# A change to a kernel

A Trainium2 kernel in Tile for eight cores. Each change is traced through the code before it is run; then its result is given, and at the end why.

## The inputs

From the reference program:

~~~python
kernel_name = 'mk_conv_seq_d2_conv_nchw128_r2_251faa'
~~~

The reference program's inputs, by name, type and shape, before any split over the cores:

~~~text
x: bfloat16 [8, 64, 64, 64]
L0_conv_k_td: bfloat16 [9, 64, 64]
L0_conv_k_dt: bfloat16 [9, 64, 64]
L0_conv_k_lr: bfloat16 [9, 64, 64]
L0_conv_k_rl: bfloat16 [9, 64, 64]
L1_conv_w_fc1: bfloat16 [16, 64]
L1_conv_ln1_w: bfloat16 [16]
L1_conv_ln1_b: bfloat16 [16]
L1_conv_w_fc2: bfloat16 [1600, 16]
L1_conv_ln2_w: bfloat16 [64]
L1_conv_ln2_b: bfloat16 [64]
L1_conv_w_expand: bfloat16 [256, 64]
L1_conv_w_shrink: bfloat16 [64, 256]
L1_conv_grn_gamma: bfloat16 [256]
L1_conv_grn_beta: bfloat16 [256]
~~~

## The kernel

This version passes the check below.

~~~python
import contextlib
from concourse import bass, mybir
from concourse.libnrt import PhysicalAddress, get_dma_mask_from_physical, logical_to_physical_core_id
from concourse.masks import make_identity
F32 = mybir.dt.float32
BF = mybir.dt.bfloat16
ALU = mybir.AluOpType
ACT = mybir.ActivationFunctionType
AX = mybir.AxisListType
CHUNKS = [(0, 256), (256, 256), (512, 512), (1024, 512), (1536, 512)]
def input_shard_spec():
    return {"x": (("core_a", "core_b", "hbm"), None, None, None)}
def route(src_rank, arm):
    base = arm.logical - arm.logical % 8
    s = logical_to_physical_core_id(base + src_rank, arm.node_id_4, trn_type="TRN2")
    d = logical_to_physical_core_id(base, arm.node_id_4, trn_type="TRN2")
    return get_dma_mask_from_physical(s, d), PhysicalAddress.from_phys(d, node_id=arm.node_id_4)
def kernel(tc, ins, outs):
    nc = tc.nc
    ins = {k: v[tuple(slice(None) for _ in v.shape)] for k, v in ins.items()}
    out = outs[0][tuple(slice(None) for _ in range(4))]
    x = ins["x"]
    xf = x.rearrange("b c h w -> (b c) (h w)")
    with tc.sbuf_pool(name="main", bufs=1) as P, contextlib.ExitStack() as scope:
        O = P.tile([128, 2048], BF, name="O")
        every = P.tile([128, 7 * 2048], BF, name="every")
        raw = P.tile([128, 4096], BF, name="raw")
        Y = P.tile([128, 64, 36], BF, name="Y")
        Z = P.tile([128, 68, 36], BF, name="Z")
        R = P.tile([128, 32, 64], BF, name="R")
        Q = P.tile([128, 2, 34, 36], BF, name="Q")
        W = {}
        kn = ["L0_conv_k_td", "L0_conv_k_dt", "L0_conv_k_lr", "L0_conv_k_rl"]
        for n in kn:
            W[n] = P.tile([128, 5, 128], BF, name="W" + n)
        def load_w(n, e0, e1):
            k = ins[n].rearrange("t i o -> i t o")
            w = W[n][:].rearrange("p d (e o) -> p (d e) o", e=2)
            e0.dma_start(out=w[0:64, 0:9, :], in_=k)
            e1.dma_start(out=w[64:128, 1:10, :], in_=k)
        def load_x(h0, h1, e0, e1):
            e0.dma_start(out=raw[64:128, h0 * 64:h1 * 64], in_=xf[:, h0 * 64:h1 * 64])
            e1.dma_start(out=raw[0:64, h0 * 64:h1 * 64 - 1], in_=xf[:, h0 * 64 + 1:h1 * 64])
        load_w(kn[0], nc.sync, nc.gpsimd)
        load_x(0, 8, nc.scalar, nc.sync)
        for n in kn:
            nc.vector.memset(W[n][0:64, 4, 64:128], 0.0)
            nc.vector.memset(W[n][64:128, 0, 0:64], 0.0)
        nc.vector.memset(Y[:, :, 0:2], 0.0)
        nc.vector.memset(Y[:, :, 34:36], 0.0)
        load_x(8, 64, nc.sync, nc.scalar)
        nc.gpsimd.memset(Z[:, 2:66, 0:2], 0.0)
        nc.gpsimd.memset(Z[:, 2:66, 34:36], 0.0)
        nc.gpsimd.memset(Z[:, 0:2, :], 0.0)
        nc.gpsimd.memset(Z[:, 66:68, :], 0.0)
        nc.gpsimd.memset(Q[:, :, 0, :], 0.0)
        nc.gpsimd.memset(Q[:, :, 33, :], 0.0)
        fc1 = P.tile([16, 128], BF, name="fc1")
        fst = P.tile([125, 13, 16], BF, name="fst")
        ln1 = P.tile([16, 2], BF, name="ln1")
        ln2 = P.tile([64, 2], BF, name="ln2")
        wex = P.tile([128, 2, 64], BF, name="wex")
        wsh = P.tile([64, 256], BF, name="wsh")
        grn = P.tile([128, 2, 2], BF, name="grn")
        load_w(kn[1], nc.sync, nc.sync)
        f2 = ins["L1_conv_w_fc2"]
        nc.sync.dma_start(out=fst[:, 0:12, :], in_=f2[0:1500].rearrange("(i p) r -> p i r", p=125))
        nc.sync.dma_start(out=fst[0:100, 12, :], in_=f2[1500:1600])
        nc.sync.dma_start(out=wex[:], in_=ins["L1_conv_w_expand"].rearrange("(g p) c -> p g c", p=128))
        nc.sync.dma_start(out=wsh[:], in_=ins["L1_conv_w_shrink"])
        for p in range(2):
            nc.sync.dma_start(out=fc1[:, 64 * p:64 * p + 64], in_=ins["L1_conv_w_fc1"])
        for i, n in enumerate(["L1_conv_ln1_w", "L1_conv_ln1_b"]):
            nc.sync.dma_start(out=ln1[:, i:i + 1], in_=ins[n].rearrange("(c a) -> c a", a=1))
        for i, n in enumerate(["L1_conv_ln2_w", "L1_conv_ln2_b"]):
            nc.sync.dma_start(out=ln2[:, i:i + 1], in_=ins[n].rearrange("(c a) -> c a", a=1))
        for i, n in enumerate(["L1_conv_grn_gamma", "L1_conv_grn_beta"]):
            nc.sync.dma_start(out=grn[:, i, :], in_=ins[n].rearrange("(g c) -> c g", g=2))
        for n in kn[2:]:
            load_w(n, nc.sync, nc.sync)
        ident = P.tile([128, 128], BF, name="ident")
        m32 = P.tile([128, 32], BF, name="m32")
        c16 = P.tile([16, 16], BF, name="c16")
        rep = P.tile([16, 128], BF, name="rep")
        selq = P.tile([128, 4], BF, name="selq")
        bmask = P.tile([128, 128], BF, name="bmask")
        b1m = P.tile([128, 128], BF, name="b1m")
        ones = P.tile([128, 128], F32, name="ones")
        mhalf = P.tile([128, 8], F32, name="mhalf")
        phalf = P.tile([128, 2], F32, name="phalf")
        f1c = P.tile([128, 128], F32, name="f1c")
        lnr = P.tile([128, 2], F32, name="lnr")
        fcr = P.tile([125, 13, 128], BF, name="fcr")
        Tp = P.tile([128, 64, 7, 7], BF, name="Tp")
        F = P.tile([128, 2, 3, 3, 128], BF, name="F")
        ln2f = P.tile([64, 1], F32, name="ln2f")
        mh = P.tile([64, 2, 128], BF, name="mh")
        weS = P.tile([64, 256], BF, name="weS")
        weT = P.tile([64, 256], BF, name="weT")
        weZ = P.tile([128, 2, 2, 256], BF, name="weZ")
        wsT = P.tile([128, 2, 128], BF, name="wsT")
        be = P.tile([128, 2], F32, name="be")
        bs = P.tile([128, 1], F32, name="bs")
        gam = P.tile([128, 2], F32, name="gam")
        warm = P.tile([128, 1], BF, name="warm")
        colsum = P.tile([128, 64], F32, name="colsum")
        psum01 = P.tile([128, 1], F32, name="psum01")
        make_identity(nc, ident[:])
        nc.gpsimd.tensor_add(m32[:], ident[:, 0:32], ident[:, 32:64])
        nc.gpsimd.tensor_add(m32[:], m32[:], ident[:, 64:96])
        nc.gpsimd.tensor_add(m32[:], m32[:], ident[:, 96:128])
        nc.gpsimd.tensor_scalar(c16[:], ident[0:16, 0:16], -1.0 / 16, 1.0 / 4096, ALU.add, ALU.mult)
        for t, v in ((selq, 0.0), (bmask, 0.0), (rep, 0.0), (ones, 1.0 / 64), (mhalf, -0.5), (phalf, 0.5), (f1c, 0.0), (fcr, 0.0), (Tp, 0.0), (F, 0.0), (weZ, 0.0)):
            nc.gpsimd.memset(t[:], v)
        for k in range(4):
            s = slice(32 * k, 32 * k + 32)
            nc.gpsimd.memset(selq[s, k:k + 1], 1.0 / 64)
            nc.gpsimd.memset(bmask[s, s], 1.0)
            nc.gpsimd.tensor_copy(rep[:, 32 * k:32 * k + 16], ident[0:16, 0:16])
        for h in range(2):
            nc.gpsimd.tensor_scalar(
                mh[:, h, :].rearrange("p (k c) -> p k c", c=32),
                ident[0:64, 32 * h:32 * h + 32].rearrange("p (k c) -> p k c", k=1).to_broadcast([64, 4, 32]), -1.0 / 64, None, ALU.add)
        def prep(PP):
            for k in range(4):
                nc.gpsimd.tensor_copy(fcr[:, 0:12, 32 * k:32 * k + 16], fst[:, 0:12, :])
                nc.gpsimd.tensor_copy(fcr[0:100, 12, 32 * k:32 * k + 16], fst[0:100, 12, :])
                yield
            t1 = PP.tile([128, 512], F32, name="t1", tag="t")
            nc.tensor.matmul(t1[:, 0:16], fc1[:], c16[:], start=True, stop=True)
            for k in range(4):
                nc.scalar.copy(f1c[:, 32 * k:32 * k + 16], t1[:, 0:16])
            yield
            t1b = PP.tile([128, 512], F32, name="t1b", tag="t")
            nc.tensor.matmul(t1b[:, 0:2], rep[:], ln1[:], start=True, stop=True)
            nc.scalar.copy(lnr[:], t1b[:, 0:2])
            yield
            nc.gpsimd.tensor_scalar(b1m[:], bmask[:], lnr[:, 1:2], None, ALU.mult)
            yield
            for k in range(4):
                tt = PP.tile([128, 512], F32, name="tt", tag="t")
                blocks = range(4 * k, min(4 * k + 4, 13))
                for j in blocks:
                    rows = 125 if j < 12 else 100
                    nc.tensor.matmul(tt[:, 125 * (j - 4 * k):125 * (j - 4 * k) + rows], fcr[0:rows, j, :], ident[0:rows, 0:rows], start=True, stop=True)
                    yield
                nch = 20 if k < 3 else 4
                nc.scalar.copy(Tp[:, 20 * k:20 * k + nch, 1:6, 1:6], tt[:, 0:25 * nch].rearrange("p (c a b) -> p c a b", a=5, b=5))
                yield
            for g in range(2):
                t2 = PP.tile([128, 512], F32, name="t2", tag="t")
                nc.tensor.matmul(t2[0:64, 0:128], wex[:, g, :], ident[:], start=True, stop=True)
                nc.scalar.copy(weT[:, 128 * g:128 * g + 128], t2[0:64, 0:128])
                yield
                t3 = PP.tile([128, 512], F32, name="t3", tag="t")
                nc.tensor.matmul(t3[:, 0:64], wsh[:, 128 * g:128 * g + 128], ident[0:64, 0:64], start=True, stop=True)
                nc.scalar.copy(wsT[:, g, 0:64], t3[:, 0:64])
                nc.scalar.copy(wsT[:, g, 64:128], t3[:, 0:64])
                yield
            nc.scalar.copy(ln2f[:], ln2[:, 0:1])
            nc.scalar.mul(weS[:], weT[:], ln2f[:])
            t4 = PP.tile([128, 512], F32, name="t4", tag="t")
            for g in range(2):
                nc.tensor.matmul(t4[:, g:g + 1], weT[:, 128 * g:128 * g + 128], ln2[:, 1:2], start=True, stop=True)
            nc.scalar.copy(be[:], t4[:, 0:2])
            nc.gpsimd.tensor_copy(gam[:], grn[:, 0, :])
            yield
            t5 = PP.tile([128, 512], F32, name="t5", tag="t")
            for g in range(2):
                nc.tensor.matmul(t5[:, 0:1], wsT[:, g, :], grn[:, 1, g:g + 1], start=(g == 0), stop=(g == 1))
            nc.scalar.copy(bs[:], t5[:, 0:1])
            yield
            for h in range(2):
                t6 = PP.tile([128, 512], F32, name="t6", tag="t")
                nc.tensor.matmul(t6[:, 0:256], mh[:, h, :], weS[:], start=True, stop=True)
                for k in range(4):
                    s = slice(32 * k, 32 * k + 32)
                    nc.scalar.copy(weZ[s, k & 1, h, :], t6[s, 0:256])
                    yield
            for k in range(4):
                ph, pw = k >> 1, k & 1
                s = slice(32 * k, 32 * k + 32)
                for dw in range(3):
                    for ow in range(2):
                        b = 2 * (dw - 1) + pw - ow + 2
                        if not 0 <= b <= 4:
                            continue
                        for h in range(2):
                            eng = nc.gpsimd.tensor_copy if h else nc.scalar.copy
                            for oh in range(2):
                                a = 2 * (0 - 1) + ph - oh + 2
                                eng(F[s, h, dw, :, 64 * oh + 32 * ow:64 * oh + 32 * ow + 32],
                                    Tp[s, 32 * h:32 * h + 32, a + 1:a + 6:2, b + 1].rearrange("p c d -> p d c"))
                        yield
            nc.scalar.activation(warm[:], be[:, 0:1], ACT.Gelu)
            yield
        hsq = P.tile([128, 1], F32, name="hsq")
        hv = P.tile([128, 1], F32, name="hv")
        hr = P.tile([128, 1], F32, name="hr")
        h1 = P.tile([128, 1], F32, name="h1")
        L0 = P.tile([128, 128], F32, name="L0")
        L = P.tile([128, 128], BF, name="L")
        wc = P.tile([128, 2, 3, 3, 128], BF, name="wc")
        G = P.tile([128, 2, 64, 64], BF, name="G")
        ss = P.tile([128, 2, 10], F32, name="ss")
        with tc.psum_pool(name="pv", bufs=1) as PV:
            hp = PV.tile([128, 16], F32, name="hp", tag="v")
            wps = PV.tile([128, 512], F32, name="wps", tag="rp")
            with tc.psum_pool(name="pscan", bufs=4) as PS, tc.psum_pool(name="pprep", bufs=2) as PP, tc.sbuf_pool(name="kscan", bufs=2) as KS:
                def keep(n, prev, reps=12):
                    nc.tensor.matmul(wps[:, 0:32 * reps], W[n][:, 2, :], prev[:, 2:34].rearrange("p (a m) -> p a m", a=1).to_broadcast([128, reps, 32]), start=True, stop=True)
                def junk(dep):
                    nc.tensor.matmul(wps[:], W[kn[3]][:, 2, :], Z[:, 2:18, 2:34], start=True, stop=True)
                def step(n, prev, new, cur, rev, acc=None):
                    ps = PS.tile([128, 32], F32, name="ps")
                    order = list(range(5))
                    if rev:
                        order = order[::-1]
                    for i, d in enumerate(order):
                        nc.tensor.matmul(ps[:], W[n][:, d, :], prev[:, d:d + 32], start=(i == 0), stop=(i == 4))
                    keep(n, prev)
                    kw = {} if acc is None else {"accum_out": acc}
                    nc.vector.scalar_tensor_tensor(out=new, in0=ps[:], scalar=0.0, in1=cur, op0=ALU.max, op1=ALU.add, **kw)
                def rawrow(h):
                    return raw[:, h * 64:h * 64 + 64:2]
                todo = prep(PP)
                nc.vector.tensor_copy(Y[:, 0, 2:34], rawrow(0))
                k = 0
                for h in range(1, 64):
                    step(kn[0], Y[:, h - 1, :], Y[:, h, 2:34], rawrow(h), k & 1)
                    k += 1
                    if h >= 36:
                        next(todo, None)
                def rephase(h):
                    q, m = h & 1, h >> 1
                    for pw in range(2):
                        dst = Z[64 * (1 - q):64 * (1 - q) + 64, 2 + pw:66:2, 2 + m]
                        src = Y[64 * (1 - pw):64 * (1 - pw) + 64, h, 2:34]
                        if pw == q:
                            nc.scalar.copy(dst, src)
                        else:
                            nc.gpsimd.tensor_copy(dst, src)
                rephase(63)
                for h in range(62, -1, -1):
                    step(kn[1], Y[:, h + 1, :], Y[:, h, 2:34], Y[:, h, 2:34], k & 1)
                    k += 1
                    rephase(h)
                cc = scope.enter_context(tc.collective(replica_groups=[list(range(8))], shared_outs=[every[:]], sems=len(CHUNKS)))
                for w in range(1, 64):
                    step(kn[2], Z[:, 1 + w, :], Z[:, 2 + w, 2:34], Z[:, 2 + w, 2:34], k & 1)
                    k += 1
                    next(todo, None)
                for _ in todo:
                    pass
                Rv = R[:].rearrange("p (m e) w -> p e m w", e=2)
                def column(w):
                    if w >= 2:
                        j = KS.tile([128, 32], BF, name="j")
                        nc.scalar.activation(j[:], Z[:, 2 + w, 2:34], ACT.Copy, accum_out=colsum[:, w:w + 1])
                    for b in range(2):
                        for q in range(2):
                            hf = 1 - q
                            dst = Rv[64 * b:64 * b + 64, q, :, w]
                            src = Z[64 * hf:64 * hf + 64, 2 + w, 2 + 16 * b:18 + 16 * b]
                            if b == hf:
                                nc.scalar.copy(dst, src)
                            else:
                                nc.gpsimd.tensor_copy(dst, src)
                column(63)
                for w in range(62, -1, -1):
                    step(kn[3], Z[:, 3 + w, :], Z[:, 2 + w, 2:34], Z[:, 2 + w, 2:34], k & 1, colsum[:, w:w + 1] if w < 2 else None)
                    k += 1
                    if w == 1:
                        nc.vector.tensor_reduce(out=psum01[:], in_=colsum[:, 1:64], axis=AX.X, op=ALU.add)
                    if w >= 1:
                        column(w)
                    if w % 16 == 0:
                        for kb in range(4):
                            ph, pw = kb >> 1, kb & 1
                            for h in range(2):
                                s0 = 64 * (1 - ph) + 32 * h
                                nc.sync.dma_start(out=Q[32 * kb:32 * kb + 32, h, 1 + w // 2:9 + w // 2, :], in_=Z[s0:s0 + 32, 2 + w + pw:18 + w:2, :])
                column(0)
                for i, c in enumerate((psum01[:], colsum[:, 0:1])):
                    nc.tensor.matmul(hp[:, 0:1], f1c[:], c, start=(i == 0), stop=(i == 1))
                nc.scalar.activation(hsq[:], hp[:, 0:1], ACT.Square)
                nc.vector.tensor_scalar(h1[:], hp[:, 0:1], lnr[:, 0:1], None, ALU.mult)
                nc.vector.tensor_scalar(L0[:], bmask[:], h1[:], None, ALU.mult)
                nc.tensor.matmul(hp[:, 8:9], ones[:], hsq[:], start=True, stop=True)
                for i in range(6):
                    junk(hsq)
                nc.vector.tensor_scalar(hv[:], hp[:, 8:9], 1e-6, None, ALU.add)
                nc.gpsimd.tensor_tensor(hr[:], hv[:], mhalf[:, 0:1], ALU.pow)
                nc.vector.scalar_tensor_tensor(out=L[:], in0=L0[:], scalar=hr[:], in1=b1m[:], op0=ALU.mult, op1=ALU.add)
            with tc.psum_pool(name="pz", bufs=2) as PZ, tc.psum_pool(name="pe", bufs=2) as PE_, tc.sbuf_pool(name="wk", bufs=2) as K:
                mb = m32[:].rearrange("p (k c) -> p k c", k=1).to_broadcast([128, 12, 32])
                for h in range(2):
                    for dw in range(3):
                        i = 3 * h + dw
                        if i % 2 == 0:
                            kp = PE_.tile([128, 2, 512], F32, name="kp", tag="e")
                        nc.tensor.matmul(kp[:, i % 2, 0:384], L[:], F[:, h, dw].rearrange("p a b -> p (a b)"), start=True, stop=True)
                        nc.vector.tensor_mul(
                            wc[:, h, dw].rearrange("p a (k c) -> p (a k) c", c=32),
                            kp[:, i % 2, 0:384].rearrange("p (k c) -> p k c", c=32), mb)
                def conv(q, nw):
                    n = 32 * nw
                    z = PZ.tile([128, 2, 256], F32, name="z")
                    for h in range(2):
                        i = 0
                        for dw in range(3):
                            for dh in range(3):
                                nc.tensor.matmul(z[:, h, 0:n].rearrange("p (w m) -> p w m", m=32), wc[:, h, dw, dh, :],
                                                 Q[:, h, q + dw:q + dw + nw, 1 + dh:33 + dh], start=(i == 0), stop=(i == 8))
                                i += 1
                    sq = K.tile([128, 2, 256], BF, name="sq")
                    zc = K.tile([128, 2, 256], BF, name="zc")
                    nc.scalar.copy(zc[:, :, 0:n], z[:, :, 0:n])
                    nc.vector.tensor_mul(sq[:, :, 0:n], zc[:, :, 0:n], zc[:, :, 0:n])
                    nb = n // 128
                    v = PV.tile([128, 2, 8], F32, name="v", tag="v")
                    for i, t in ((1, zc), (0, sq)):
                        for b in range(nb):
                            for h in range(2):
                                nc.tensor.matmul(v[:, i, 4 * b:4 * b + 4], t[:, h, 128 * b:128 * b + 128], selq[:], start=(h == 0), stop=(h == 1))
                    u2 = K.tile([128, 8], F32, name="u2")
                    nc.scalar.activation(u2[:, 0:4 * nb], v[:, 1, 0:4 * nb], ACT.Square)
                    ve = K.tile([128, 8], F32, name="ve")
                    nc.vector.scalar_tensor_tensor(out=ve[:, 0:4 * nb], in0=v[:, 0, 0:4 * nb], scalar=1e-6, in1=u2[:, 0:4 * nb], op0=ALU.add, op1=ALU.subtract)
                    rs = K.tile([128, 8], BF, name="rs")
                    nc.vector.tensor_scalar(ve[:, 0:4 * nb], ve[:, 0:4 * nb], 1e-6, None, ALU.max)
                    nc.gpsimd.tensor_tensor(rs[:, 0:4 * nb], ve[:, 0:4 * nb], mhalf[:, 0:4 * nb], ALU.pow)
                    return q, nw, zc, rs
                def rest(q, nw, zc, rs, k, last):
                    n = 32 * nw
                    rp = PV.tile([128, 256], F32, name="rp", tag="rp")
                    for b in range(n // 128):
                        for j in range(4):
                            nc.tensor.matmul(rp[32 * j:32 * j + 32, 128 * b:128 * b + 128], rs[:, 4 * b + j:4 * b + j + 1].to_broadcast([128, 32]), ident[:], start=True, stop=True)
                    zn = K.tile([128, 2, 256], BF, name="zn")
                    nc.vector.tensor_mul(zn[:, :, 0:n], rp[:, 0:n].rearrange("p (h f) -> p h f", h=1).to_broadcast([128, 2, n]), zc[:, :, 0:n])
                    for g in range(2):
                        e = PE_.tile([128, 2, 512], F32, name="e", tag="e")
                        ev = e[:, :, 0:2 * n].rearrange("p h (m w e) -> p h e w m", e=2, w=nw)
                        for pw in range(2):
                            for h in range(2):
                                for ph in range(2):
                                    s = slice(64 * ph, 64 * ph + 64)
                                    nc.tensor.matmul(ev[:, ph, pw], weZ[s, pw, h, 128 * g:128 * g + 128], zn[s, h, 0:n], start=(h == 0), stop=(h == 1))
                        ws = slice(2 * q, 2 * q + 2 * nw)
                        gv = G[:, g, :, ws].rearrange("p (m e) w -> p e m w", e=2)
                        nc.scalar.activation(gv, e[:, :, 0:2 * n].rearrange("p e (m w) -> p e m w", w=2 * nw), ACT.Gelu, bias=be[:, g:g + 1])
                        jk = K.tile([128, 64, 16], BF, name="jk")
                        hs = 64 if g == 0 else 32
                        gw = G[:, g, 0:hs, ws]
                        nc.vector.tensor_tensor_reduce(out=jk[:, 0:hs, 0:2 * nw], in0=gw, in1=gw, scale=1.0, scalar=0.0, op0=ALU.mult, op1=ALU.add, accum_out=ss[:, g, k:k + 1])
                        if hs == 32:
                            nc.scalar.activation(jk[:, hs:64, 0:2 * nw], G[:, g, hs:64, ws], ACT.Square, accum_out=ss[:, g, 5 + k:6 + k])
                nc.gpsimd.memset(ss[:, 0, 5:10], 0.0)
                parts = [(28, 4), (20, 8), (12, 8), (4, 8), (0, 4)]
                pend = None
                for k, (q, nw) in enumerate(parts):
                    cur = conv(q, nw)
                    if pend is not None:
                        rest(*pend, k - 1, False)
                    pend = cur
                rest(*pend, 4, True)
                s2 = P.tile([128, 2], F32, name="s2")
                gx = P.tile([128, 2], F32, name="gx")
                gg = P.tile([128, 2], F32, name="gg")
                mn = P.tile([128, 1], F32, name="mn")
                rn = P.tile([128, 1], F32, name="rn")
                sc = P.tile([128, 2], F32, name="sc")
                wf = P.tile([128, 2, 64], BF, name="wf")
                nc.vector.tensor_reduce(out=s2[:], in_=ss[:], axis=AX.X, op=ALU.add)
                nc.gpsimd.tensor_tensor(gx[:], s2[:], phalf[:, 0:2], ALU.pow)
                nc.vector.tensor_add(mn[:], gx[:, 0:1], gx[:, 1:2])
                nc.vector.tensor_mul(gg[:], gx[:], gam[:])
                mp = PV.tile([128, 1], F32, name="mp", tag="v")
                nc.tensor.matmul(mp[:], ones[:], mn[:], start=True, stop=True)
                nc.vector.tensor_scalar(rn[:], mp[:], 0.25, 1e-6, ALU.mult, ALU.add)
                nc.vector.reciprocal(rn[:], rn[:])
                nc.vector.tensor_scalar(sc[:], gg[:], rn[:], 1.0, ALU.mult, ALU.add)
                for g in range(2):
                    nc.vector.tensor_scalar(wf[:, g, :], wsT[:, g, 0:64], sc[:, g:g + 1], None, ALU.mult)
        Gf = G[:].rearrange("p g h w -> p g (h w)")
        Rf = R[:].rearrange("p h w -> p (h w)")
        with tc.psum_pool(name="po", bufs=4) as PO:
            for j, (s0, n) in enumerate(CHUNKS):
                o = PO.tile([128, 512], F32, name="o")
                for b in range(2):
                    for g in range(2):
                        f0 = 2048 * b + s0
                        nc.tensor.matmul(o[64 * b:64 * b + 64, 0:n], wf[:, g, :], Gf[:, g, f0:f0 + n], start=(g == 0), stop=(g == 1))
                nc.vector.scalar_tensor_tensor(out=O[:, s0:s0 + n], in0=o[:, 0:n], scalar=bs[:], in1=Rf[:, s0:s0 + n], op0=ALU.add, op1=ALU.add)
        of = out.rearrange("r c h w -> r c (h w)")
        for arm in tc.SwitchCoreId([mybir.EngineType.Pool, mybir.EngineType.SP]):
            rank = arm.logical % 8
            if rank:
                mask, pa = route(rank, arm)
                for j, (s0, n) in enumerate(CHUNKS):
                    e0 = 7 * s0 + (rank - 1) * n
                    cc.remote_dma(every[:, e0:e0 + n], O[:, s0:s0 + n], remote_sem=cc.sems[j], pid=pa.pnc, routing_id=pa.rid, dma_engine_mask=mask)
            else:
                cc.wait_entry_barrier(synchronizes=[])
                inc = sum(bin(route(r, arm)[0]).count("1") for r in range(1, 8))
                for j, (s0, n) in enumerate(CHUNKS):
                    cc.wait_inc(cc.sems[j], inc, acquire=[every[:, 7 * s0:7 * (s0 + n)]])
                def own(j):
                    s0, n = CHUNKS[j]
                    for b in range(2):
                        nc.sync.dma_start(out=of[0, :, 2048 * b + s0:2048 * b + s0 + n], in_=O[64 * b:64 * b + 64, s0:s0 + n])
                def others(j):
                    s0, n = CHUNKS[j]
                    for b in range(2):
                        nc.sync.dma_start(
                            out=of[1:8, :, 2048 * b + s0:2048 * b + s0 + n].rearrange("r c f -> c r f"),
                            in_=every[64 * b:64 * b + 64, 7 * s0:7 * (s0 + n)].rearrange("p (r f) -> p r f", r=7))
                own(0)
                own(1)
                others(0)
                others(1)
                own(2)
                others(2)
                own(3)
                others(3)
                own(4)
                others(4)
~~~

## The check

Each version is built for the chip and then run in the instruction-level simulator with its race detector on. The run must end, and the outputs must be finite and agree with the reference within bounds. A version can fail by a data race, a semaphore race, a deadlock, NaN or inf, wrong values, a read of memory that it has not written, or a refusal by the build. The simulator fills memory that was never written with NaN and refuses most reads of bytes that still belong to an earlier tile. Tile gives a tile its slot at its first write; tiles of one tag take their slots in the order in which the code first writes them, while other ready work may be reordered; a deadlock over slots is found when the kernel is built.

## Change 1, to the kernel above

~~~diff
--- before.py
+++ after.py
@@ -103,6 +103,8 @@
         bs = P.tile([128, 1], F32, name="bs")
         gam = P.tile([128, 2], F32, name="gam")
         warm = P.tile([128, 1], BF, name="warm")
+        eps = P.tile([128, 1], F32, name="eps")
+        nc.gpsimd.memset(eps[:], 1e-6)
         colsum = P.tile([128, 64], F32, name="colsum")
         psum01 = P.tile([128, 1], F32, name="psum01")
         make_identity(nc, ident[:])
@@ -192,7 +194,7 @@
                                 eng(F[s, h, dw, :, 64 * oh + 32 * ow:64 * oh + 32 * ow + 32],
                                     Tp[s, 32 * h:32 * h + 32, a + 1:a + 6:2, b + 1].rearrange("p c d -> p d c"))
                         yield
-            nc.scalar.activation(warm[:], be[:, 0:1], ACT.Gelu)
+            nc.scalar.activation(warm[:], ones[:, 0:1], ACT.Sqrt)
             yield
         hsq = P.tile([128, 1], F32, name="hsq")
         hv = P.tile([128, 1], F32, name="hv")
@@ -206,11 +208,13 @@
         with tc.psum_pool(name="pv", bufs=1) as PV:
             hp = PV.tile([128, 16], F32, name="hp", tag="v")
             wps = PV.tile([128, 512], F32, name="wps", tag="rp")
+            def junk():
+                nc.tensor.matmul(wps[:], W[kn[3]][:, 2, :], Z[:, 2:18, 2:34], start=True, stop=True)
+            def hot(i):
+                nc.tensor.matmul(wps[:], W[kn[3]][:, 2, :], G[:, 1, 0:64, 0:8], start=True, stop=True)
             with tc.psum_pool(name="pscan", bufs=4) as PS, tc.psum_pool(name="pprep", bufs=2) as PP, tc.sbuf_pool(name="kscan", bufs=2) as KS:
                 def keep(n, prev, reps=12):
                     nc.tensor.matmul(wps[:, 0:32 * reps], W[n][:, 2, :], prev[:, 2:34].rearrange("p (a m) -> p a m", a=1).to_broadcast([128, reps, 32]), start=True, stop=True)
-                def junk(dep):
-                    nc.tensor.matmul(wps[:], W[kn[3]][:, 2, :], Z[:, 2:18, 2:34], start=True, stop=True)
                 def step(n, prev, new, cur, rev, acc=None):
                     ps = PS.tile([128, 32], F32, name="ps")
                     order = list(range(5))
@@ -280,109 +284,216 @@
                             for h in range(2):
                                 s0 = 64 * (1 - ph) + 32 * h
                                 nc.sync.dma_start(out=Q[32 * kb:32 * kb + 32, h, 1 + w // 2:9 + w // 2, :], in_=Z[s0:s0 + 32, 2 + w + pw:18 + w:2, :])
-                column(0)
-                for i, c in enumerate((psum01[:], colsum[:, 0:1])):
-                    nc.tensor.matmul(hp[:, 0:1], f1c[:], c, start=(i == 0), stop=(i == 1))
-                nc.scalar.activation(hsq[:], hp[:, 0:1], ACT.Square)
-                nc.vector.tensor_scalar(h1[:], hp[:, 0:1], lnr[:, 0:1], None, ALU.mult)
-                nc.vector.tensor_scalar(L0[:], bmask[:], h1[:], None, ALU.mult)
-                nc.tensor.matmul(hp[:, 8:9], ones[:], hsq[:], start=True, stop=True)
-                for i in range(6):
-                    junk(hsq)
-                nc.vector.tensor_scalar(hv[:], hp[:, 8:9], 1e-6, None, ALU.add)
-                nc.gpsimd.tensor_tensor(hr[:], hv[:], mhalf[:, 0:1], ALU.pow)
-                nc.vector.scalar_tensor_tensor(out=L[:], in0=L0[:], scalar=hr[:], in1=b1m[:], op0=ALU.mult, op1=ALU.add)
-            with tc.psum_pool(name="pz", bufs=2) as PZ, tc.psum_pool(name="pe", bufs=2) as PE_, tc.sbuf_pool(name="wk", bufs=2) as K:
-                mb = m32[:].rearrange("p (k c) -> p k c", k=1).to_broadcast([128, 12, 32])
-                for h in range(2):
+                pass
+            ms = scope.enter_context(contextlib.ExitStack())
+            ms.enter_context(tc.manual_schedule(engines={mybir.EngineType.PE, mybir.EngineType.Activation, mybir.EngineType.DVE, mybir.EngineType.Pool}))
+            for i, c in enumerate((psum01[:], colsum[:, 0:1])):
+                nc.tensor.matmul(hp[:, 0:1], f1c[:], c, start=(i == 0), stop=(i == 1))
+            for i in range(2):
+                junk()
+            nc.scalar.activation(hsq[:], hp[:, 0:1], ACT.Square)
+            nc.vector.tensor_scalar(h1[:], hp[:, 0:1], lnr[:, 0:1], None, ALU.mult)
+            nc.vector.tensor_scalar(L0[:], bmask[:], h1[:], None, ALU.mult)
+            nc.tensor.matmul(hp[:, 8:9], ones[:], hsq[:], start=True, stop=True)
+            for i in range(4):
+                junk()
+            nc.scalar.activation(hv[:], hp[:, 8:9], ACT.Sqrt, bias=eps[:])
+            nc.scalar.activation(warm[:], be[:, 0:1], ACT.Gelu)
+            column(0)
+            nc.vector.reciprocal(hr[:], hv[:])
+            nc.vector.scalar_tensor_tensor(out=L[:], in0=L0[:], scalar=hr[:], in1=b1m[:], op0=ALU.mult, op1=ALU.add)
+            with tc.psum_pool(name="pz", bufs=2) as PZ, tc.psum_pool(name="pe", bufs=2) as PE_, tc.sbuf_pool(name="wk", bufs=3) as K:
+                parts = [(28, 4), (20, 8), (12, 8), (4, 8), (0, 4)]
+                T = [{} for _ in parts]
+                def A(k, h):
+                    q, nw = parts[k]
+                    n = 32 * nw
+                    t = T[k]
+                    if h == 0:
+                        t["z"] = PZ.tile([128, 2, 256], F32, name="z")
+                    i = 0
                     for dw in range(3):
-                        i = 3 * h + dw
-                        if i % 2 == 0:
-                            kp = PE_.tile([128, 2, 512], F32, name="kp", tag="e")
-                        nc.tensor.matmul(kp[:, i % 2, 0:384], L[:], F[:, h, dw].rearrange("p a b -> p (a b)"), start=True, stop=True)
-                        nc.vector.tensor_mul(
-                            wc[:, h, dw].rearrange("p a (k c) -> p (a k) c", c=32),
-                            kp[:, i % 2, 0:384].rearrange("p (k c) -> p k c", c=32), mb)
-                def conv(q, nw):
-                    n = 32 * nw
-                    z = PZ.tile([128, 2, 256], F32, name="z")
-                    for h in range(2):
-                        i = 0
-                        for dw in range(3):
-                            for dh in range(3):
-                                nc.tensor.matmul(z[:, h, 0:n].rearrange("p (w m) -> p w m", m=32), wc[:, h, dw, dh, :],
-                                                 Q[:, h, q + dw:q + dw + nw, 1 + dh:33 + dh], start=(i == 0), stop=(i == 8))
-                                i += 1
-                    sq = K.tile([128, 2, 256], BF, name="sq")
-                    zc = K.tile([128, 2, 256], BF, name="zc")
-                    nc.scalar.copy(zc[:, :, 0:n], z[:, :, 0:n])
-                    nc.vector.tensor_mul(sq[:, :, 0:n], zc[:, :, 0:n], zc[:, :, 0:n])
-                    nb = n // 128
+                        for dh in range(3):
+                            nc.tensor.matmul(t["z"][:, h, 0:n].rearrange("p (w m) -> p w m", m=32), wc[:, h, dw, dh, :],
+                                             Q[:, h, q + dw:q + dw + nw, 1 + dh:33 + dh], start=(i == 0), stop=(i == 8))
+                            i += 1
+                def Bz(k):
+                    n = 32 * parts[k][1]
+                    t = T[k]
+                    t["zc"] = K.tile([128, 2, 256], BF, name="zc")
+                    nc.scalar.copy(t["zc"][:, :, 0:n], t["z"][:, :, 0:n])
+                def Bs(k):
+                    n = 32 * parts[k][1]
+                    t = T[k]
+                    t["sq"] = K.tile([128, 2, 256], BF, name="sq")
+                    zc = t["zc"][:, :, 0:n]
+                    nc.vector.tensor_mul(t["sq"][:, :, 0:n], zc, zc)
+                def C(k):
+                    t = T[k]
+                    nb = parts[k][1] // 4
                     v = PV.tile([128, 2, 8], F32, name="v", tag="v")
-                    for i, t in ((1, zc), (0, sq)):
+                    for i, d in ((1, t["zc"]), (0, t["sq"])):
                         for b in range(nb):
                             for h in range(2):
-                                nc.tensor.matmul(v[:, i, 4 * b:4 * b + 4], t[:, h, 128 * b:128 * b + 128], selq[:], start=(h == 0), stop=(h == 1))
+                                nc.tensor.matmul(v[:, i, 4 * b:4 * b + 4], d[:, h, 128 * b:128 * b + 128], selq[:], start=(h == 0), stop=(h == 1))
                     u2 = K.tile([128, 8], F32, name="u2")
                     nc.scalar.activation(u2[:, 0:4 * nb], v[:, 1, 0:4 * nb], ACT.Square)
                     ve = K.tile([128, 8], F32, name="ve")
                     nc.vector.scalar_tensor_tensor(out=ve[:, 0:4 * nb], in0=v[:, 0, 0:4 * nb], scalar=1e-6, in1=u2[:, 0:4 * nb], op0=ALU.add, op1=ALU.subtract)
-                    rs = K.tile([128, 8], BF, name="rs")
                     nc.vector.tensor_scalar(ve[:, 0:4 * nb], ve[:, 0:4 * nb], 1e-6, None, ALU.max)
-                    nc.gpsimd.tensor_tensor(rs[:, 0:4 * nb], ve[:, 0:4 * nb], mhalf[:, 0:4 * nb], ALU.pow)
-                    return q, nw, zc, rs
-                def rest(q, nw, zc, rs, k, last):
-                    n = 32 * nw
+                    t["rs"] = K.tile([128, 8], BF, name="rs")
+                    nc.gpsimd.tensor_tensor(t["rs"][:, 0:4 * nb], ve[:, 0:4 * nb], mhalf[:, 0:4 * nb], ALU.pow)
+                def D(k):
+                    t = T[k]
+                    n = 32 * parts[k][1]
+                    rs = t["rs"]
                     rp = PV.tile([128, 256], F32, name="rp", tag="rp")
                     for b in range(n // 128):
                         for j in range(4):
                             nc.tensor.matmul(rp[32 * j:32 * j + 32, 128 * b:128 * b + 128], rs[:, 4 * b + j:4 * b + j + 1].to_broadcast([128, 32]), ident[:], start=True, stop=True)
-                    zn = K.tile([128, 2, 256], BF, name="zn")
-                    nc.vector.tensor_mul(zn[:, :, 0:n], rp[:, 0:n].rearrange("p (h f) -> p h f", h=1).to_broadcast([128, 2, n]), zc[:, :, 0:n])
-                    for g in range(2):
-                        e = PE_.tile([128, 2, 512], F32, name="e", tag="e")
-                        ev = e[:, :, 0:2 * n].rearrange("p h (m w e) -> p h e w m", e=2, w=nw)
-                        for pw in range(2):
-                            for h in range(2):
-                                for ph in range(2):
-                                    s = slice(64 * ph, 64 * ph + 64)
-                                    nc.tensor.matmul(ev[:, ph, pw], weZ[s, pw, h, 128 * g:128 * g + 128], zn[s, h, 0:n], start=(h == 0), stop=(h == 1))
-                        ws = slice(2 * q, 2 * q + 2 * nw)
-                        gv = G[:, g, :, ws].rearrange("p (m e) w -> p e m w", e=2)
-                        nc.scalar.activation(gv, e[:, :, 0:2 * n].rearrange("p e (m w) -> p e m w", w=2 * nw), ACT.Gelu, bias=be[:, g:g + 1])
-                        jk = K.tile([128, 64, 16], BF, name="jk")
-                        hs = 64 if g == 0 else 32
-                        gw = G[:, g, 0:hs, ws]
-                        nc.vector.tensor_tensor_reduce(out=jk[:, 0:hs, 0:2 * nw], in0=gw, in1=gw, scale=1.0, scalar=0.0, op0=ALU.mult, op1=ALU.add, accum_out=ss[:, g, k:k + 1])
-                        if hs == 32:
-                            nc.scalar.activation(jk[:, hs:64, 0:2 * nw], G[:, g, hs:64, ws], ACT.Square, accum_out=ss[:, g, 5 + k:6 + k])
+                    t["zn"] = K.tile([128, 2, 256], BF, name="zn")
+                    nc.vector.tensor_mul(t["zn"][:, :, 0:n], rp[:, 0:n].rearrange("p (h f) -> p h f", h=1).to_broadcast([128, 2, n]), t["zc"][:, :, 0:n])
+                def E(k, g):
+                    t = T[k]
+                    nw = parts[k][1]
+                    n = 32 * nw
+                    t[g] = PE_.tile([128, 2, 512], F32, name="e", tag="e")
+                    ev = t[g][:, :, 0:2 * n].rearrange("p h (m w e) -> p h e w m", e=2, w=nw)
+                    for pw in range(2):
+                        for h in range(2):
+                            for ph in range(2):
+                                s = slice(64 * ph, 64 * ph + 64)
+                                nc.tensor.matmul(ev[:, ph, pw], weZ[s, pw, h, 128 * g:128 * g + 128], t["zn"][s, h, 0:n], start=(h == 0), stop=(h == 1))
+                def ws(k):
+                    q, nw = parts[k]
+                    return slice(2 * q, 2 * q + 2 * nw)
+                def GE(k, g):
+                    nw = parts[k][1]
+                    gv = G[:, g, :, ws(k)].rearrange("p (m e) w -> p e m w", e=2)
+                    nc.scalar.activation(gv, T[k][g][:, :, 0:64 * nw].rearrange("p e (m w) -> p e m w", w=2 * nw), ACT.Gelu, bias=be[:, g:g + 1])
+                def S(k, g, part=None):
+                    n = 2 * parts[k][1]
+                    jk = K.tile([128, 64, 16], BF, name="jk")
+                    hs = {None: slice(0, 64), 0: slice(0, 32), 1: slice(32, 64)}[part]
+                    gw = G[:, g, hs, ws(k)]
+                    if part == 1:
+                        nc.scalar.activation(jk[:, hs, 0:n], gw, ACT.Square, accum_out=ss[:, g, 5 + k:6 + k])
+                    else:
+                        nc.vector.tensor_tensor_reduce(out=jk[:, hs, 0:n], in0=gw, in1=gw, scale=1.0, scalar=0.0, op0=ALU.mult, op1=ALU.add, accum_out=ss[:, g, k:k + 1])
+                kc = K.tile([128, 6, 384], BF, name="kc")
+                kps = [None] * 6
+                def kp(i):
+                    if i % 2 == 0:
+                        kps[i] = kps[i + 1] = PE_.tile([128, 2, 512], F32, name="kp", tag="e")
+                    nc.tensor.matmul(kps[i][:, i % 2, 0:384], L[:], F[:, i // 3, i % 3].rearrange("p a b -> p (a b)"), start=True, stop=True)
+                def mask(i, eng, src):
+                    eng.tensor_mul(wc[:, i // 3, i % 3].rearrange("p a (k c) -> p (a k) c", c=32),
+                                   src.rearrange("p (k c) -> p k c", c=32),
+                                   m32[:].rearrange("p (k c) -> p k c", k=1).to_broadcast([128, 12, 32]))
+                def direct(i):
+                    mask(i, nc.vector, kps[i][:, i % 2, 0:384])
+                def staged(i, eng):
+                    nc.scalar.copy(kc[:, i, :], kps[i][:, i % 2, 0:384])
+                    mask(i, eng, kc[:, i, :])
                 nc.gpsimd.memset(ss[:, 0, 5:10], 0.0)
-                parts = [(28, 4), (20, 8), (12, 8), (4, 8), (0, 4)]
-                pend = None
-                for k, (q, nw) in enumerate(parts):
-                    cur = conv(q, nw)
-                    if pend is not None:
-                        rest(*pend, k - 1, False)
-                    pend = cur
-                rest(*pend, 4, True)
+                for i in range(4):
+                    kp(i)
+                direct(0)
+                staged(1, nc.vector)
+                kp(4)
+                kp(5)
+                staged(4, nc.gpsimd)
+                direct(2)
+                staged(3, nc.vector)
+                staged(5, nc.vector)
+                A(0, 0)
+                A(0, 1)
+                Bz(0)
+                Bs(0)
+                A(1, 0)
+                C(0)
+                A(1, 1)
+                Bz(1)
+                Bs(1)
+                D(0)
+                A(2, 0)
+                C(1)
+                E(0, 0)
+                E(0, 1)
+                GE(0, 0)
+                GE(0, 1)
+                A(2, 1)
+                Bz(2)
+                Bs(2)
+                S(0, 0)
+                S(0, 1, 0)
+                S(0, 1, 1)
+                A(3, 0)
+                D(1)
+                C(2)
+                A(3, 1)
+                Bz(3)
+                Bs(3)
+                E(1, 0)
+                E(1, 1)
+                GE(1, 0)
+                C(3)
+                GE(1, 1)
+                A(4, 0)
+                D(2)
+                A(4, 1)
+                S(1, 1, 1)
+                Bz(4)
+                E(2, 0)
+                E(2, 1)
+                GE(2, 0)
+                S(1, 0)
+                Bs(4)
+                D(3)
+                C(4)
+                GE(2, 1)
+                S(1, 1, 0)
+                S(2, 0)
+                E(3, 0)
+                E(3, 1)
+                GE(3, 0)
+                GE(3, 1)
+                D(4)
+                S(2, 1, 0)
+                E(4, 0)
+                E(4, 1)
+                GE(4, 0)
+                GE(4, 1)
+                S(2, 1, 1)
+                S(3, 1, 1)
+                S(4, 1, 1)
+                S(3, 0)
+                S(3, 1, 0)
+                S(4, 0)
+                S(4, 1, 0)
                 s2 = P.tile([128, 2], F32, name="s2")
                 gx = P.tile([128, 2], F32, name="gx")
                 gg = P.tile([128, 2], F32, name="gg")
                 mn = P.tile([128, 1], F32, name="mn")
                 rn = P.tile([128, 1], F32, name="rn")
-                sc = P.tile([128, 2], F32, name="sc")
+                wg = P.tile([128, 2, 64], F32, name="wg")
                 wf = P.tile([128, 2, 64], BF, name="wf")
+                for i in range(4):
+                    hot(i)
                 nc.vector.tensor_reduce(out=s2[:], in_=ss[:], axis=AX.X, op=ALU.add)
                 nc.gpsimd.tensor_tensor(gx[:], s2[:], phalf[:, 0:2], ALU.pow)
                 nc.vector.tensor_add(mn[:], gx[:, 0:1], gx[:, 1:2])
-                nc.vector.tensor_mul(gg[:], gx[:], gam[:])
                 mp = PV.tile([128, 1], F32, name="mp", tag="v")
                 nc.tensor.matmul(mp[:], ones[:], mn[:], start=True, stop=True)
+                for i in range(3):
+                    hot(i)
+                nc.vector.tensor_mul(gg[:], gx[:], gam[:])
+                for g in range(2):
+                    nc.vector.tensor_scalar(wg[:, g, :], wsT[:, g, 0:64], gg[:, g:g + 1], None, ALU.mult)
                 nc.vector.tensor_scalar(rn[:], mp[:], 0.25, 1e-6, ALU.mult, ALU.add)
                 nc.vector.reciprocal(rn[:], rn[:])
-                nc.vector.tensor_scalar(sc[:], gg[:], rn[:], 1.0, ALU.mult, ALU.add)
-                for g in range(2):
-                    nc.vector.tensor_scalar(wf[:, g, :], wsT[:, g, 0:64], sc[:, g:g + 1], None, ALU.mult)
+                nc.vector.scalar_tensor_tensor(out=wf[:], in0=wg[:], scalar=rn[:], in1=wsT[:, :, 0:64], op0=ALU.mult, op1=ALU.add)
+                ms.close()
         Gf = G[:].rearrange("p g h w -> p g (h w)")
         Rf = R[:].rearrange("p h w -> p (h w)")
         with tc.psum_pool(name="po", bufs=4) as PO:
~~~

### Trace

1. The diff, hunk by hunk.
 - `eps` [128,1] F32 is added in `main`, with a Pool memset to 1e-6.
 - The `warm` activation in `prep` becomes `Sqrt` on `ones[:, 0:1]`.
 - `junk` moves out and loses its argument. A new `hot` is defined: a matmul into `wps[:]`, reading `W[kn[3]]` and `G[:, 1, 0:64, 0:8]`.
 - The statistics tail leaves the `pscan`/`pprep`/`kscan` block and enters `tc.manual_schedule` for PE, Activation, DVE and Pool. `hr` is now a Sqrt activation plus a DVE reciprocal, and `column(0)` follows the Gelu warm-up.
 - `conv`/`rest` are split into `A, Bz, Bs, C, D, E, GE, S` with a hand-written order. Pool `wk` goes to bufs=3, and `kc`, `kp`, `mask`, `direct` and `staged` are new.
 - The end uses `wg` instead of `sc`, with calls of `hot` around the `mp` matmul.

2. `eps` and the Sqrt. The memset is written before the activation reads it as `bias=eps[:]`, a [128,1] SBUF operand. `hv` = sqrt(hp+1e-6), and the reciprocal of that equals the old `pow` with -0.5. `hp[:, 8:9]` is written by the `ones` matmul just above. The value is preserved.

3. Do names outlive their pools? `column(0)` is now called after `kscan` closes. The body allocates from `KS` only under `if w >= 2`, so w=0 does no allocation; it copies Z columns to R, which live in `main`. `hp` and `wps` live in `pv`, which is still open. Nothing dangling here.

4. PSUM space. `pv` has tags `v` and `rp` at one bank each. `pz` has 2 tiles of 2×256×4 = 2048 bytes, so 2 banks. `pe` has 2 tiles of 4096 bytes, so 4 banks. 2+2+4 = 8 banks, exactly what exists.

5. Tag `e` with two slots, in written order. kp(0,1) takes slot 0 and kp(2,3) slot 1. `kp(4)` needs slot 0, whose readers `direct(0)` and `staged(1, ...)` are listed earlier. E(0,0) needs the slot of kp(2,3), read by `direct(2)` and `staged(3, ...)`, both earlier. E(0,1) needs that of kp(4,5), read by `staged(4)` and `staged(5)`, both earlier. E(1,0) follows GE(0,0) and E(1,1) follows GE(0,1). E(2,·), E(3,·) and E(4,·) each follow both GE of the part before. No cycle.

6. Tag `z`, two slots: A(2,0) follows Bz(0), A(3,0) follows Bz(1), A(4,0) follows Bz(2). Tags `zc` and `rs`, three slots: Bz(3) and C(3) follow D(0), while Bz(4) and C(4) follow D(1). Each `jk` tile is touched by one instruction. These close by order.

7. Tag `v`, one slot: `hp` is last read by the Sqrt activation, listed before C(0). Each C(k) reads its `v` through `u2` and `ve` before the next C, and `mp` comes last. Closes too.

8. Tag `rp`, one slot. Which tiles use it, and when is each last touched? `wps = PV.tile([128, 512], F32, name="wps", tag="rp")` gets the slot at its first write, in the first `keep` of the scan. Later writers are the `junk()` calls. Then D(0) to D(4) each create `rp = PV.tile([128, 256], F32, name="rp", tag="rp")` and write it. After S(4,1,0) the code runs `for i in range(4): hot(i)`, and `hot` is `nc.tensor.matmul(wps[:], ...)`. `wps` is never rebound, so this is the original tile, written again after five other tiles of the same one-slot tag.

9. Could `wps` give up its slot before D(0)? A tile's release depends on all its accessors, and the `hot` matmuls are accessors of `wps`. The release therefore waits for the last `hot(2)` after the `mp` matmul. D(0)'s first write to `rp` waits for that release, since bufs=1.

10. Can `hot` be brought ahead of D(0)? PE is in the manual schedule, so D(0) precedes `hot` there. Suppose free reordering anyway: `hot` reads `G[:, 1, 0:64, 0:8]`. Columns 0:8 are `ws(4)` for (q=0, nw=4), written by GE(4,1). GE(4,1) reads the tile of E(4,1), which reads `zn` of D(4), which reads the `rp` tile of D(4). That tile comes after D(0) in the tag. So D(0) → release of `wps` → `hot` → GE(4,1) → D(4) → D(0). The last three `hot` calls also sit behind `mp`, which needs all of `ss`. The cycle has no exit on any schedule.

11. Is the passing version exposed? There `junk` and `keep` all come before the first `rp` write, so the slot is handed over once. In the changed version the `junk()` calls alone would still be harmless; the `hot` calls make the difference.

12. Remaining places. `staged(4, nc.gpsimd)` reads `kc` in SBUF, so Pool does not touch PSUM. `direct` has one PSUM input and one SBUF input on DVE. `wf` = wg·rn + wsT matches wsT·(gg·rn + 1). `hot`'s moving operand is 64×8 = 512 columns, one bank. `ss[:, 1, 5:10]` is filled by S(k,1,1) for k=0..4, `ss[:, 0, 5:10]` by the memset, and columns 0:5 of both groups by the DVE halves. No values fault appears.

13. Weighing. The only fault is the cycle over the single `rp` slot; it depends on no timing and is met while slots are assigned, before any simulation. The forecast is that the build finds a deadlock over slots at D(0). A lesser possibility is that the stale use of `wps` is reported as an access to another tile's bytes, but the release rule points to the deadlock.

Verdict before the run: it deadlocks (chance of passing: 4 in 100).

### Result

The version deadlocked.

~~~text
concourse.bass_interp.DeadlockException: Deadlock detected!
Tile rp_3067 (needed by I-3068, InstMatmult from kernel.py::353) is waiting for a slot of tag 'rp' (without tag= or offset=, a tile's tag is its name) of pool 'pv' (bufs=1); all of that tag's slots are held by wps_230.
If the tiles on a line above must be live at the same time, raise bufs= for their tag or give some of them another tag.
Core 0, ins I-3069, InstMatmult from kernel.py::353 deadlocked waiting for instruction I-3068, InstMatmult from kernel.py::353 to start in instruction I-3069
Core 0, ins I-3070, InstMatmult from kernel.py::353 deadlocked waiting for instruction I-3069, InstMatmult from kernel.py::353 to start in instruction I-3070
Core 0, ins I-3073, InstTensorTensor from kernel.py::355 deadlocked waiting for instruction I-3068, InstMatmult from kernel.py::353 to complete in instruction I-3073
Core 0, ins I-3073, InstTensorTensor from kernel.py::355 deadlocked waiting for instruction I-3070, InstMatmult from kernel.py::353 to complete in instruction I-3073
Core 0, ins I-3073, InstTensorTensor from kernel.py::355 deadlocked waiting for instruction I-3071, Inst
~~~

## Trying a fix

Steps 8 to 10 of the trace found this fault. The message names it: `rp_3067`, needed by I-3068 from line 353 in `D(0)`, waits for tag `rp` of pool `pv` (bufs=1), held by `wps_230`, which the late `hot` calls still write. Those calls need their own tile, first written after `D(4)`.

~~~diff
--- before.py
+++ after.py
@@ -479,4 +479,5 @@
                 wg = P.tile([128, 2, 64], F32, name="wg")
                 wf = P.tile([128, 2, 64], BF, name="wf")
+                wps = PV.tile([128, 512], F32, name="wps2", tag="rp")
                 for i in range(4):
                     hot(i)
~~~

The name `wps` is rebound before the first `hot` call, so the old tile ends with the last `junk()` and `D(0)` can take the slot. The new tile follows the `rp` tile of `D(4)`, whose last reader is its `zn` multiply, listed earlier. The size fits the tag, so PSUM stays at eight banks. All other reused slots are released earlier in written order. The remaining risk is a fault in the manual schedule that the deadlock hid. Chance of passing: 85 in 100.

The patched version passed the check.

The run confirms that the cycle is gone and that no further fault shows in the check; the patched version was not run on a chip. The patch cures the fault and keeps every part of the change. It gives up no overlap: `hot` already waits, through `G[:, 1, 0:64, 0:8]`, for `GE(4, 1)`, which comes after the last reader of the `rp` tile of `D(4)`. The printed code shows no other place to mend.

## Why change 1 failed

A tile holds its slot until its last accessor is done, and with one slot the next tile of the tag cannot be written before that. The first half is Tile's release rule, and the message bears it out by naming the holder. Before the change, `keep` and `junk` were the only writers of `wps`, and both came before the first call of `rest`, the former counterpart of `D(0)`. So `wps` gave up the slot once and never needed it again, and the five `rp` tiles then took it in turn.

On a chip. The build stops while the instructions are being ordered, so no program exists and nothing reaches a chip.

The trace in hindsight. The forecast before the change was run was right. Steps 8 to 10 decided it, and they hold. Recounted: 1+1+2+4 = 8 PSUM banks, five `rp` tiles, seven `hot` matmuls, and part 4 covering columns 0:8.

Step 9 rested on the release following all accessors, and the deadlock bears that out. Step 13's lesser possibility, a stale access reported instead, did not occur. Step 11 says that in the passing version the slot is handed over once. That is true only of the handover from `wps`: the slot then passes on through the five `rp` tiles. The patched version keeps the remaining schedule and the other tags, and its pass supports steps 5 to 7 and 12.

To carry over. When a change adds a late read or write to a tile in a tag with one slot, list every other tile of that tag first written between the old last use and the new one. If the new access must come after any of them, through data or through a fixed order on an engine, the old tile can never give up the slot.
